# A change to a kernel

A Trainium2 kernel in raw Bass. Each change is traced through the code before it is run; then its result is given, and at the end why.

## The inputs

The reference program's inputs, by name, type and shape:

~~~text
x: float32 [8, 256, 256]
cond_8: float32 [8, 8]
L0_cond_skill_gate: float32 [8, 256, 1024]
L0_cond_skill_up: float32 [8, 256, 1024]
L0_cond_skill_down: float32 [8, 1024, 256]
L0_cond_shared_gate: float32 [256, 1024]
L0_cond_shared_up: float32 [256, 1024]
L0_cond_shared_down: float32 [1024, 256]
L0_attn_in_proj_weight: float32 [768, 256]
L0_attn_in_proj_bias: float32 [768]
L0_attn_out_w: float32 [256, 256]
L0_attn_out_b: float32 [256]
L0_cond2_W_base: float32 [256, 256]
L0_cond2_b_base: float32 [256]
L0_cond2_As: float32 [8, 16, 256]
L0_cond2_Bs: float32 [8, 256, 16]
L0_ffn_Ws1: float32 [256, 1024]
L0_ffn_bs1: float32 [1024]
L0_ffn_Ws2: float32 [512, 256]
L0_ffn_bs2: float32 [256]
L0_ffn_We1: float32 [12, 256, 1536]
L0_ffn_be1: float32 [12, 1536]
L0_ffn_We2: float32 [12, 768, 256]
L0_ffn_be2: float32 [12, 256]
L0_ffn_Wr: float32 [256, 12]
L0_ffn_br: float32 [12]
~~~

## The kernel

This version passes the check below. Parts that the changes do not touch are left out, as marked.

~~~python
from contextlib import ExitStack
import numpy as np
import concourse.bass as bass
from concourse import mybir
F32 = mybir.dt.float32
F32R = mybir.dt.float32r
I32 = mybir.dt.int32
U32 = mybir.dt.uint32
ALU = mybir.AluOpType
ACT = mybir.ActivationFunctionType
AX_X = mybir.AxisListType.X
ds = bass.ds
P = 128
B, S, D = 8, 256, 256
T = B * S
C = D // P
TT = T // P
COND_E, COND_I, COND_K = 8, 1024, 2
PAIR = 2 * P
PIECE = C * PAIR
CHUNK = 3 * PIECE
COND_PAIRS = COND_I // PAIR
MLPS = 1 + COND_K
H, HD = 16, 16
EPS = 1e-3
SG = 4
SGP = S // SG
GRP = 16
NG = SGP // GRP
SGT = SGP * B
LR = 16
LORA_SCALE = 2.0
E, HS, HR = 12, 512, 768
TAU = 1.5
ES = 256
NT = (2 * T + E * (ES - 1)) // ES
SLOTS = NT * ES
# ... lines 38 to 45 stand in the diff
C_IOTA = C_SEG + TT * E
C_J256 = C_IOTA + E
C_TILE = C_J256 + E * 8
C_W = C_TILE + NT * E
V_BQ, V_BK, V_OB, V_BB, V_BA, V_BG, V_W = 0, 2, 4, 6, 8, 12, 16
R_BV, R_BS2, R_BR, R_W = 0, D, 2 * D, 2 * D + E
W_QKV, W_O, W_B, W_A, W_L, W_W = 0, 1536, 2048, 2560, 2816, 3072
class Chip:
    def __init__(self, ins, out):
        self.xT = ins["xT"]
        self.cond_8 = ins["cond_8"]
        self.cond_w = ins["cond_w"]
        self.ffn_w = ins["ffn_w"]
        self.shared_w = ins["shared_w"]
        self.attn_w = ins["attn_w"]
        self.vec = ins["vec"]
        self.rows = ins["rows"]
        self.router = ins["router"]
        self.lora_w = ins["lora_w"]
        self.be1 = ins["be1"]
        self.be2 = ins["be2"]
        self.consts = ins["consts"]
        self.out = out
def stage_cond(nc, k):
    with ExitStack() as ctx:
        def sb(name, shape, dt=F32):
            return ctx.enter_context(nc.sbuf_tensor("a_" + name, shape, dt))
        def ps(name, shape, dt=F32):
            return ctx.enter_context(nc.psum_tensor("a_" + name, shape, dt))
        def sem(name):
            return ctx.enter_context(nc.semaphore("a_" + name))
        RING = 4
        NQ = 2 * MLPS * COND_PAIRS
        BQ = NQ // 2
        XP = COND_PAIRS * COND_K
# ... lines 81 to 139 left out
        def _(sp):
# ... lines 141 to 148 left out
            sp.dma_start(k.vec_sb[:, :], k.vec).then_inc(par_in, 16)
            sp.dma_start(k.rows_sb[:, :], k.rows).then_inc(par_in, 16)
            sp.dma_start(k.head_sb[:, :], k.consts[:, 0:C_HEAD]).then_inc(par_in, 16)
# ... lines 152 to 186 left out
        def _(act):
            act.wait_ge(route, 1)
            act.wait_ge(cond_in, 16)
            act.activation(ex[:, :], cond[:, :], ACT.Exp, bias=neg_top[:, 0:1], accum_out=ex_sum[:, 0:1]).then_inc(exped, 1)
            def weight_heads(slot, raw, landed):
                act.wait_ge(raw_in[raw], landed)
                for i in range(3):
                    act.activation(w_hi[:, slot, i * PIECE:(i + 1) * PIECE],
                                   w_raw[raw][:, i * PIECE:(i + 1) * PIECE], ACT.Copy).then_inc(w_hi_ok, 1)
            def x_heads(half, landed):
                act.wait_ge(x_in[half], landed)
                act.activation(x_hi[half][:, :, :], x_raw[half][:, :, :], ACT.Copy).then_inc(x_hi_ok, 1)
# ... lines 199 to 202 left out
            def step(it, last):
                for q in range(NQ):
                    half, ql = divmod(q, BQ)
# ... lines 206 to 209 left out
                    act.activation(h_hi[q % 2][:, :], hid[q % 2][:, :], ACT.Copy).then_inc(h_hi_ok, 1)
# ... lines 211 to 221 left out
        def _(dve):
# ... lines 223 to 227 left out
            dve.sem_inc(hid_ok, 2)
            dve.sem_inc(c_ok, 2)
# ... lines 230 to 233 left out
            then(dve.tensor_scalar(prob[:, :], ex[:, :], ex_rec[:, 0:1], None, ALU.mult))
# ... lines 235 to 238 left out
            then(dve.tensor_scalar(wk[:, :], top[:, 0:COND_K], pair_rec[:, 0:1], None, ALU.mult))
            then(dve.tensor_scalar(wk1[:, :], wk[:, :], 1.0 / 12, None, ALU.mult))
            then(dve.tensor_scalar(wk[:, :], wk[:, :], 1.0 - 1.0 / 12, None, ALU.mult))
# ... lines 242 to 245 left out
            def weight_tails(slot, raw, heads):
                for i in range(3):
                    dve.wait_ge(w_hi_ok, heads + i + 1)
                    cols = slice(i * PIECE, (i + 1) * PIECE)
# ... lines 250 to 260 left out
            def step(it, last):
                for q in range(NQ):
                    half, ql = divmod(q, BQ)
# ... lines 264 to 267 left out
                    dve.scalar_tensor_tensor(hid[q % 2][:, :], ps_u[q % 2][:, :], w, g_act[q % 2][:, :],
                                             ALU.mult, ALU.mult).then_inc(hid_ok, 1)
# ... lines 270 to 286 left out
        def _(pe):
            pe.sem_inc(down_ok, 2)
# ... lines 289 to 291 left out
            def gate_up(it, q):
                half, ql = divmod(q % NQ, BQ)
# ... lines 294 to 304 left out
                for dst, off in ((ps_g[q % 2], 0), (ps_u[q % 2], PIECE)):
                    for i in range(2):
                        for c in range(C):
                            cols = slice(off + c * PAIR + i * P, off + c * PAIR + (i + 1) * P)
# ... lines 309 to 312 left out
                            mm = pe.matmul(o, wl, x_hi[half][:, c, :], start=False, stop=(c == C - 1))
                mm.then_inc(gu_ok, 1)
            def down(it, q):
                half, ql = divmod(q, BQ)
# ... lines 317 to 320 left out
                for d in range(C):
                    for i in range(2):
                        cols = slice(2 * PIECE + i * D + d * P, 2 * PIECE + i * D + (d + 1) * P)
# ... lines 324 to 326 left out
                        pe.matmul(o, wh, hh, start=(ql == 0 and d == 0 and i == 0), stop=False, skip_group_check=True)
                        pe.matmul(o, wh, hl, start=False, stop=False, skip_group_check=True)
                        mm = pe.matmul(o, wl, hh, start=False, stop=(ql == BQ - 1 and i == 1), skip_group_check=True)
                mm.then_inc(down_ok, 1)
            pe.wait_ge(w_lo_ok, 3 * COND_PAIRS)
            gate_up(0, 0)
            def step(it, last):
                for q in range(NQ):
                    if not (last and q == NQ - 1):
                        gate_up(it, q + 1)
                    down(it, q)
            with pe.Fori(0, STEPS - 1) as it:
                step(it, False)
            step(STEPS - 1, True)
def span(start, n):
    return slice(start, start + n) if isinstance(start, int) else ds(start, n)
def three(pe, o, sh, sl, mh, ml, first, last):
    pe.matmul(o, sh, mh, start=first, stop=False)
    pe.matmul(o, sh, ml, start=False, stop=False)
    return pe.matmul(o, sl, mh, start=False, stop=last)
def stage_attention(nc, k):
    with ExitStack() as ctx:
        def sb(name, shape, dt=F32):
            return ctx.enter_context(nc.sbuf_tensor("b_" + name, shape, dt))
        def ps(name, shape, dt=F32):
            return ctx.enter_context(nc.psum_tensor("b_" + name, shape, dt))
        def sem(name):
            return ctx.enter_context(nc.semaphore("b_" + name))
        ROWS = 32
        NJ = P // ROWS
        NS = NG * NJ
        WN = W_B
        VW = 2 * ROWS
        PW = (W_W - W_B) // BLK
        SW = CHUNK // BLK
# ... lines 362 to 372 stand in the diff
        v_lo = sb("v_lo", [P, NG, H // 2, 2, VW], F32R)
        sm = [sb(f"sm{i}", [P, 4, P]) for i in range(2)]
        sm_hi = [sb(f"sm_hi{i}", [P, 4, P], F32R) for i in range(4)]
        sm_lo = [sb(f"sm_lo{i}", [P, 4, P], F32R) for i in range(4)]
        frame = sb("frame", [P, 2, VW])
        num = sb("num", [P, C, P])
        den = sb("den", [P, C, P])
        rec = sb("rec", [P, C, P])
        an = [sb(f"an{i}", [P, C, P]) for i in range(2)]
        at_hi = sb("at_hi", [P, C, SGT], F32R)
        at_lo = sb("at_lo", [P, C, SGT], F32R)
        o_tmp = [sb(f"o_tmp{i}", [P, SGT]) for i in range(C)]
        ps_a = [ps(f"ps_a{i}", [P, SGT]) for i in range(2)]
        ps_s = [ps(f"ps_s{i}", [P, 4 * P]) for i in range(2)]
        ps_o = [ps(f"ps_o{i}", [VW, NJ, C, P]) for i in range(2)]
        cst_in = sem("cst_in")
        sh_in = sem("sh_in")
        x_in = sem("x_in")
        w_hi_ok = sem("w_hi_ok")
# ... lines 392 to 398 stand in the diff
        c_hi_ok = sem("c_hi_ok")
        c_lo_ok = sem("c_lo_ok")
        pj_ok = sem("pj_ok")
        qk_ok = sem("qk_ok")
        v_ok = sem("v_ok")
        v_hi_ok = sem("v_hi_ok")
        v_lo_ok = sem("v_lo_ok")
        s_ok = sem("s_ok")
        m_ok = sem("m_ok")
        sm_hi_ok = sem("sm_hi_ok")
        sm_lo_ok = sem("sm_lo_ok")
        pv_ok = sem("pv_ok")
        den_ok = sem("den_ok")
        num_ok = sem("num_ok")
        rec_ok = sem("rec_ok")
        n_ok = sem("n_ok")
        ahi_ok = sem("ahi_ok")
        alo_ok = sem("alo_ok")
        op_ok = sem("op_ok")
        o_ok = sem("o_ok")
        x2_ok = sem("x2_ok")
        block = ctx.enter_context(nc.Block())
        @block.sync
        def _(sp):
            sp.dma_start(sh_raw[:, :], k.shared_w[0]).then_inc(sh_in, 16)
            sp.dma_start(k.cst[:, :], k.consts).then_inc(cst_in, 16)
            x_v = k.xT.rearrange("p c (b s) -> p c b s", b=B)
            with sp.Fori(0, SG) as it:
                sp.wait_ge(x2_ok, it * 2 + 2)
                for c in range(C):
                    sp.dma_start(x_raw[:, c, :, :], x_v[:, c, :, ds(it * SGP, SGP)]).then_inc(x_in, 16)
            sp.wait_ge(cst_in, 16)
            sp.wait_ge(late_lo_ok, PW + SW)
            sp.dma_start(sh_raw[:, :], k.shared_w[1]).then_inc(sh_in, 16)
        def grouped(ap):
# ... lines 434 to 438 left out
        def late_piece(i):
            if i < PW:
                cols = slice(i * BLK, (i + 1) * BLK)
                return k.lora_hi[:, cols], k.lora_lo[:, cols], k.attn_raw[:, W_B + i * BLK:W_B + (i + 1) * BLK]
            j, t = divmod(i - PW, SW)
            cols = slice(t * BLK, (t + 1) * BLK)
# ... lines 445 to 447 left out
        def _(pool):
            pool.sem_inc(sm_lo_ok, 2)
            pool.sem_inc(alo_ok, 2)
            pool.wait_ge(zero_ok, 3)
            pool.tensor_scalar(v_lo[:, :, :, :, :].rearrange("p g h o d -> p (g h) (o d)"),
                               frame[:, :, :].rearrange("p o d -> p (o d)").unsqueeze(1).broadcast_to(
                                   [P, NG * H // 2, 2 * VW]), 0.0, None, ALU.mult).then_inc(lo_zero_ok, 1)
            pool.wait_ge(lo_zero_ok, 1)
            def value_tails(it):
                for g in range(NG):
                    pool.wait_ge(v_hi_ok, it * NG + g + 1)
                    for o in range(2):
                        cols = slice(o * HD, (o + 1) * HD)
                        ins = pool.tensor_tensor(v_lo[:, g, :, o, cols], v_raw[:, g, :, o, :],
                                                 v_hi[:, g, :, o, cols].bitcast(F32), ALU.subtract)
                    ins.then_inc(v_lo_ok, 1)
            def attended_tails(it, g):
                pool.wait_ge(ahi_ok, it * NG + g + 1)
                cols = slice(g * P, (g + 1) * P)
                pool.tensor_tensor(at_lo[:, :, cols], an[g % 2][:, :, :], at_hi[:, :, cols].bitcast(F32), ALU.subtract
                                   ).then_inc(alo_ok, 1)
            def step(it, last):
                for n in range(NS):
                    pool.wait_ge(sm_hi_ok, it * NS + n + 1)
                    pool.tensor_tensor(sm_lo[n % 4][:, :, :], sm[n % 2][:, :, :], sm_hi[n % 4][:, :, :].bitcast(F32),
                                       ALU.subtract).then_inc(sm_lo_ok, 1)
                    if n >= NJ and n % NJ == 3:
                        attended_tails(it, n // NJ - 1)
                attended_tails(it, NG - 1)
                if not last:
                    value_tails(it + 1)
            value_tails(0)
            with pool.Fori(0, SG - 1) as it:
                step(it, False)
            step(SG - 1, True)
        @block.scalar
        def _(act):
# ... lines 485 to 498 stand in the diff
                                   ).then_inc(qk_ok, 1)
            def value_heads(it):
                for g in range(NG):
                    act.wait_ge(v_ok, it * NG + g + 1)
                    for o in range(2):
                        ins = act.activation(v_hi[:, g, :, o, o * HD:(o + 1) * HD], v_raw[:, g, :, o, :], ACT.Copy)
                    ins.then_inc(v_hi_ok, 1)
            def numerators(it, g):
                act.wait_ge(pv_ok, it * NS + (g + 1) * NJ + 4)
                act.wait_ge(n_ok, it * NG + g + 1)
                for j in range(NJ):
                    ins = act.activation(num[j * ROWS:(j + 1) * ROWS, :, :],
                                         ps_o[g % 2][0:ROWS, j, :, :], ACT.Copy)
                ins.then_inc(num_ok, 1)
            def attended_heads(it, g):
                act.wait_ge(n_ok, it * NG + g + 2)
                act.activation(at_hi[:, :, g * P:(g + 1) * P], an[g % 2][:, :, :], ACT.Copy).then_inc(ahi_ok, 1)
            def step(it, last):
                for n in range(NS):
# ... lines 518 to 523 stand in the diff
                        attended_heads(it, n // NJ - 1)
                    if not last and n == 1:
                        act.wait_ge(pj_ok, it * 8 + 8)
                        c_heads(it + 1)
                    if last and n < LATE:
                        if n in (PW, PW + SW):
                            act.wait_ge(sh_in, 16 * ((n - PW) // SW + 1))
                        hi, _, raw = late_piece(n)
                        act.activation(hi, raw, ACT.Copy).then_inc(late_hi_ok, 1)
                if not last:
                    queries_keys(it + 1)
                numerators(it, NG - 1)
                attended_heads(it, NG - 1)
                if not last:
                    value_heads(it + 1)
                for e in range(C):
                    act.wait_ge(op_ok, it * 2 + e + 1)
                    act.wait_ge(x2_ok, it * 2 + e + 1)
                    act.activation(o_tmp[e][:, :], ps_a[e][:, :], ACT.Identity, bias=k.vec_sb[:, V_OB + e:V_OB + e + 1]
                                   ).then_inc(o_ok, 1)
            c_heads(0)
# ... lines 545 to 553 stand in the diff
            step(SG - 1, True)
        @block.vector
        def _(dve):
            dve.sem_inc(m_ok, 2)
# ... lines 558 to 569 stand in the diff
                    dve.tensor_tensor(v_raw[:, g, :, :, :].rearrange("p h o d -> p (h o d)"), ps_a[g % 2][:, 0:D],
                                      k.rows_sb[:, R_BV:R_BV + D], ALU.add).then_inc(v_ok, 1)
            def norm(it, g):
                dve.wait_ge(pv_ok, it * NS + (g + 1) * NJ + 4)
                for j in range(NJ):
                    ins = dve.tensor_scalar(den[j * ROWS:(j + 1) * ROWS, :, :],
                                            ps_o[g % 2][ROWS:VW, j, :, :],
                                            EPS, None, ALU.max)
                ins.then_inc(den_ok, 1)
                dve.wait_ge(den_ok, it * NG + g + 3)
                dve.reciprocal(rec[:, :, :], den[:, :, :]).then_inc(rec_ok, 1)
                dve.wait_ge(rec_ok, it * NG + g + 1)
                dve.wait_ge(num_ok, it * NG + g + 3)
                dve.wait_ge(alo_ok, it * NG + g + 1)
                dve.tensor_tensor(an[g % 2][:, :, :], num[:, :, :], rec[:, :, :], ALU.mult).then_inc(n_ok, 1)
            def step(it, last):
                for n in range(NS):
                    dve.wait_ge(s_ok, it * NS + n + 2)
# ... lines 588 to 593 stand in the diff
                        c_tails(it + 1)
                    if last and n < LATE:
# ... lines 596 to 601 stand in the diff
                dve.wait_ge(x_in, it * 32 + 32)
                for e in range(C):
# ... lines 604 to 618 stand in the diff
                dve.memset(frame[:, o, ROWS + o * HD:ROWS + (o + 1) * HD], 1.0).then_inc(zero_ok, 1)
            dve.wait_ge(zero_ok, 3)
            dve.tensor_copy(v_hi[:, :, :, :, :].rearrange("p g h o d -> p (g h) (o d)"),
                            frame[:, :, :].rearrange("p o d -> p (o d)").unsqueeze(1).broadcast_to(
                                [P, NG * H // 2, 2 * VW])).then_inc(ones_ok, 1)
            values(0)
            with dve.Fori(0, SG - 1) as it:
                step(it, False)
            step(SG - 1, True)
        @block.tensor
        def _(pe):
            pe.sem_inc(s_ok, 1)
            pe.sem_inc(pv_ok, 4)
            pe.sem_inc(o_ok, 2)
            pe.sem_inc(num_ok, 2)
            def query_key(it, n):
                e, base = n % 2, (n // 2) * D
                if n < 2:
                    if not (isinstance(it, int) and it == 0):
                        pe.wait_ge(o_ok, it * 2 + n - 1)
                else:
                    pe.wait_ge(qk_ok, it * 4 + n - 1)
                for c in range(C):
                    cols = slice(c * 3 * D + base + e * P, c * 3 * D + base + (e + 1) * P)
                    mm = three(pe, ps_a[n % 2][:, :], w_hi[:, cols], w_lo[:, cols], c_hi[:, c, :], c_lo[:, c, :],
                               c == 0, c == C - 1)
                mm.then_inc(pj_ok, 1)
            def value(it, g):
                if g < 2:
                    pe.wait_ge(qk_ok, it * 4 + g + 3)
                else:
                    pe.wait_ge(v_ok, it * NG + g - 1)
                tok = slice(g * P, (g + 1) * P)
                for c in range(C):
                    cols = slice(c * 3 * D + 2 * D, (c + 1) * 3 * D)
                    mm = three(pe, ps_a[g % 2][:, 0:D], c_hi[:, c, tok], c_lo[:, c, tok], w_hi[:, cols], w_lo[:, cols],
                               c == 0, c == C - 1)
# ... lines 656 to 667 stand in the diff
                g, j = divmod(n, NJ)
                if j == 0:
                    pe.wait_ge(num_ok, it * NG + g + 1)
                    pe.wait_ge(den_ok, it * NG + g + 1)
                    pe.wait_ge(v_lo_ok, it * NG + g + 1)
                pe.wait_ge(sm_lo_ok, it * NS + n + 3)
                for e in range(C):
                    for o in range(2):
                        s, pair = 2 * e + o, e * (H // 4) + j
                        out = ps_o[g % 2][:, j, e, :]
                        vh, vl = v_hi[:, g, pair, o, :], v_lo[:, g, pair, o, :]
                        pe.matmul(out, vh, sm_hi[n % 4][:, s, :], start=(j % 2 == 0 and s == 0), stop=False,
                                  skip_group_check=True)
                        pe.matmul(out, vh, sm_lo[n % 4][:, s, :], start=False, stop=False, skip_group_check=True)
                        mm = pe.matmul(out, vl, sm_hi[n % 4][:, s, :], start=False, stop=(o == 1),
                                       skip_group_check=True)
                mm.then_inc(pv_ok, 1)
            def output(it, last):
                pe.wait_ge(alo_ok, it * NG + NG + 2)
                for e in range(C):
                    if not last:
                        pe.wait_ge(v_ok, it * NG + NG + NG - 1 + e)
                    for c in range(C):
                        cols = slice(W_O + c * D + e * P, W_O + c * D + (e + 1) * P)
                        mm = three(pe, ps_a[e][:, :], w_hi[:, cols], w_lo[:, cols], at_hi[:, c, :], at_lo[:, c, :],
                                   c == 0, c == C - 1)
                    mm.then_inc(op_ok, 1)
            def step(it, last):
                for n in range(NS):
                    scores(it, n)
                    if n >= 2:
                        pv(it, n - 2)
                if not last:
                    pe.wait_ge(c_lo_ok, it * 2 + 4)
                    query_key(it + 1, 0)
                pv(it, NS - 2)
                if not last:
                    query_key(it + 1, 1)
                pv(it, NS - 1)
# ... lines 707 to 724 left out
def stage_lora(nc, k):
    with ExitStack() as ctx:
        def sb(name, shape, dt=F32):
            return ctx.enter_context(nc.sbuf_tensor("c_" + name, shape, dt))
        def ps(name, shape, dt=F32):
            return ctx.enter_context(nc.psum_tensor("c_" + name, shape, dt))
        def sem(name):
            return ctx.enter_context(nc.semaphore("c_" + name))
# ... lines 733 to 778 left out
        def _(pool):
            pool.sem_inc(y_lo_ok, 2)
# ... lines 781 to 787 left out
        def _(act):
            def x_heads(it):
                act.activation(x_hi[:, :, :], x2_of(it), ACT.Copy).then_inc(x_hi_ok, 1)
            def hidden_heads(it):
                act.wait_ge(ha_ok, it * 2 + 2)
                act.activation(ha_hi[:, :], ha[:, :], ACT.Copy).then_inc(ha_hi_ok, 1)
            def outputs(it):
                for o in range(C):
                    act.wait_ge(ym_ok, it * 2 + o + 1)
                    act.wait_ge(y_lo_ok, it * 2 + o + 1)
                    act.activation(y[:, o, :], ps_y[o][:, :], ACT.Identity, bias=k.vec_sb[:, V_BB + o:V_BB + o + 1]
                                   ).then_inc(y_ok, 1)
                for o in range(C):
                    act.wait_ge(y_ok, it * 2 + o + 1)
                    act.activation(k.y_hi[:, o, span(it * BLK, BLK)], y[:, o, :], ACT.Copy).then_inc(y_hi_ok, 1)
# ... lines 803 to 811 left out
        def _(dve):
            R = 4
            dve.sem_inc(lg_ok, 1)
            dve.sem_inc(yn_ok, 2)
# ... lines 816 to 819 left out
            def hidden(it):
                dve.wait_ge(h_ok, it + 1)
                for b in range(2):
                    cols = slice(b * S, (b + 1) * S)
                    dve.tensor_scalar(ha[:, cols], ps_h[:, cols], lora_w[:, span(it * 2 + b, 1)], None, ALU.mult
# ... lines 825 to 831 left out
            def choices(it):
# ... lines 833 to 838 left out
                dve.tensor_scalar(lt[:, :, :], logit[:, :, :], 1.0 / TAU, None, ALU.mult).then_inc(lg_ok, 1)
# ... lines 840 to 858 left out
            dve.tensor_scalar(lora_w[:, :], lora_raw[:, :], LORA_SCALE, None, ALU.mult).then_inc(lw_ok, 1)
# ... lines 860 to 867 left out
        def _(pe):
            def base(it):
                pe.wait_ge(x_lo_ok, it + 1)
                for c in range(C):
                    cols = slice(A0 + c * P, A0 + (c + 1) * P)
                    mm = three(pe, ps_h[:, :], k.lora_hi[:, cols], k.lora_lo[:, cols], x_hi[:, c, :], x_lo[:, c, :],
                               c == 0, c == C - 1)
                mm.then_inc(h_ok, 1)
                for o in range(C):
                    if not (isinstance(it, int) and it == 0):
                        pe.wait_ge(y_ok, it * 2 + o - 1)
                    for c in range(C):
                        cols = slice(c * D + o * P, c * D + (o + 1) * P)
                        mm = three(pe, ps_y[o][:, :], k.lora_hi[:, cols], k.lora_lo[:, cols], x_hi[:, c, :],
                                   x_lo[:, c, :], c == 0, False)
                mm.then_inc(yb_ok, 1)
            def lora(it):
                pe.wait_ge(ha_lo_ok, it + 1)
                for o in range(C):
                    cols = slice(L0 + o * P, L0 + (o + 1) * P)
                    three(pe, ps_y[o][:, :], k.lora_hi[:, cols], k.lora_lo[:, cols], ha_hi[:, :], ha_lo[:, :], False,
                          True).then_inc(ym_ok, 1)
            def finish(it):
                pe.wait_ge(y_ok, it * 2 + 2)
                pe.wait_ge(lg_ok, it + 1)
                for u in range(U):
                    for c in range(C):
                        mm = pe.matmul(ps_l[:, u, :], y[:, c, u * P:(u + 1) * P], router[:, c, :],
                                       start=(c == 0), stop=(c == C - 1))
                mm.then_inc(lm_ok, 1)
                for i in range(2):
                    pe.wait_ge(yn_ok, it * 2 + i + 1)
                    for u in range(2):
                        for c in range(C):
                            tok = slice((2 * i + u) * P, (2 * i + u + 1) * P)
                            mm = pe.transpose(ps_t[i][:, u, c * P:(c + 1) * P], y[:, c, tok],
                                              k.head_sb[:, C_ID:C_ID + P])
                    mm.then_inc(t_ok, 1)
# ... lines 906 to 913 left out
def stage_route(nc, k):
    with ExitStack() as ctx:
        def sb(name, shape, dt=F32):
            return ctx.enter_context(nc.sbuf_tensor("d_" + name, shape, dt))
        def ps(name, shape, dt=F32):
            return ctx.enter_context(nc.psum_tensor("d_" + name, shape, dt))
        def sem(name):
            return ctx.enter_context(nc.semaphore("d_" + name))
        NI = HS // P
        U = BLK // P
        ITP = 2
        cst, vec, rows, one_hot = k.cst, k.vec_sb, k.rows_sb, k.one_hot
# ... lines 926 to 949 left out
        ps_a = [ps(f"ps_a{i}", [P, BLK]) for i in range(2)]
# ... lines 951 to 971 left out
        def _(sp):
# ... lines 973 to 981 left out
            for i in range(2):
                sp.sem_inc(base_out[i], 16)
# ... lines 984 to 1000 left out
        def _(act):
            act.activation(ex[:, :], k.dif[:, :], ACT.Exp).then_inc(exped, 1)
            with act.Fori(0, NB) as it:
                for i in range(NI):
                    act.wait_ge(ag_ok, it * NI + i + 1)
                    act.activation(g_act[i % 2][:, :], ps_g[i % 2][:, :], ACT.Gelu, bias=vec[:, V_BG + i:V_BG + i + 1]
# ... lines 1007 to 1009 left out
                    act.activation(h_hi[i % 2][:, :], hid[i % 2][:, :], ACT.Copy).then_inc(h_hi_ok, 1)
        @block.vector
        def _(dve):
# ... lines 1013 to 1017 left out
            dve.sem_inc(hid_ok, 2)
            dve.sem_inc(base_ok, 2)
# ... lines 1020 to 1023 left out
            then(dve.tensor_tensor(k.gate[1][:, :], ex[:, :], k.gate[0][:, :], ALU.mult))
            dve.wait_ge(ranks, 1)
            then(dve.tensor_copy(tot[:, :, :], ps_r[1][:, :, :].rearrange("p t e -> p e t")))
            then(dve.tensor_tensor_scan(inc[:, :, :].rearrange("p e t -> p (e t)"), cst[:, C_SEG:C_SEG + TT * E],
                                        tot[:, :, :].rearrange("p e t -> p (e t)"), 0.0, ALU.mult, ALU.add))
# ... lines 1029 to 1032 left out
            then(dve.tensor_tensor_scan(tend[:, :], cst[:, C_ONE:C_ONE + E], tiles[:, :], 0.0, ALU.mult, ALU.add))
            then(dve.tensor_tensor(tbeg[:, :], tend[:, :], tiles[:, :], ALU.subtract))
            then(dve.tensor_scalar(sbase[:, :], tbeg[:, :], float(ES), None, ALU.mult))
            then(dve.tensor_tensor(slot[:, :, :], ps_r[0][:, :, :], exc[:, :, :].rearrange("p e t -> p t e"), ALU.add))
            then(dve.tensor_tensor(slot2[:, :, :], slot[:, :, :], sbase[:, :].unsqueeze(1).broadcast_to([P, TT, E]), ALU.add))
            for j in range(2):
                ins = dve.tensor_tensor(mine[j][:, :, :], one_hot[j][:, :, :], slot2[:, :, :], ALU.mult)
# ... lines 1040 to 1049 left out
            with dve.Fori(0, NB) as it:
                for i in range(NI):
                    dve.wait_ge(gelu_ok, it * NI + i + 1)
                    dve.scalar_tensor_tensor(hid[i % 2][:, :], ps_a[i % 2][:, :], vec[:, V_BA + i:V_BA + i + 1],
                                             g_act[i % 2][:, :], ALU.add, ALU.mult).then_inc(hid_ok, 1)
# ... lines 1055 to 1064 left out
        def _(pe):
            pe.sem_inc(down_ok, 2)
            def act_gate(it, i):
                j, t = divmod(i, ITP)
                pe.wait_ge(hid_ok, it * NI + i + 1)
                tok = span((it + i // NI) * BLK, BLK)
                i, j = i % NI, j % (NI // ITP)
                for dst, off in ((ps_a[i % 2], 0), (ps_g[i % 2], PIECE)):
                    for c in range(C):
                        cols = slice(off + c * PAIR + t * P, off + c * PAIR + (t + 1) * P)
                        wh, wl = w_hi[:, j, cols], w_lo[:, j, cols]
                        pe.matmul(dst[:, :], wh, k.y_hi[:, c, tok], start=(c == 0), stop=False)
                        pe.matmul(dst[:, :], wh, k.y_lo[:, c, tok], start=False, stop=False)
                        mm = pe.matmul(dst[:, :], wl, k.y_hi[:, c, tok], start=False, stop=(c == C - 1))
                mm.then_inc(ag_ok, 1)
            def down(it, i):
                j, t = divmod(i, ITP)
                pe.wait_ge(h_lo_ok, it * NI + i + 1)
                cols = slice(2 * PIECE + t * D, 2 * PIECE + (t + 1) * D)
                wh, wl = w_hi[:, j, cols], w_lo[:, j, cols]
                for u in range(U):
                    tok = slice(u * P, (u + 1) * P)
                    hh, hl = h_hi[i % 2][:, tok], h_lo[i % 2][:, tok]
# ... lines 1088 to 1091 left out
                    mm = pe.matmul(o, hl, wh, start=False, stop=last, skip_group_check=True)
                mm.then_inc(down_ok, 1)
            def residual(it):
                pe.wait_ge(x_in, it * 32 + 32)
                pe.wait_ge(base_ok, it * 2 + 2)
                for u in range(U):
                    for c in range(C):
                        mm = pe.matmul(ps_o[u // 2][:, u % 2, c * P:(c + 1) * P], x_raw[:, c, u * P:(u + 1) * P],
                                       cst[:, C_ID:C_ID + P], start=(u % 2 == 0 and c == 0), stop=False,
                                       skip_group_check=True)
                mm.then_inc(res_ok, 1)
# ... lines 1103 to 1118 left out
def stage_experts(nc, k):
    with ExitStack() as ctx:
        def sb(name, shape, dt=F32):
            return ctx.enter_context(nc.sbuf_tensor("e_" + name, shape, dt))
        def ps(name, shape, dt=F32):
            return ctx.enter_context(nc.psum_tensor("e_" + name, shape, dt))
        def sem(name):
            return ctx.enter_context(nc.semaphore("e_" + name))
        NP = FFN_PAIRS
# ... lines 1128 to 1131 left out
        NI = HR // P
# ... lines 1133 to 1147 left out
        ps_a = [ps(f"ps_a{i}", [P, 2, ES]) for i in range(2)]
# ... lines 1149 to 1173 left out
        def _(sp):
            sp.dma_start(ident[:, :], k.consts[:, C_ID:C_ID + P]).then_inc(id_in, 16)
            def tile(it, half):
                t = it * 2 + half
                static = isinstance(it, int)
                tt = slice(t, t + 1) if static else ds(t, 1)
# ... lines 1180 to 1193 left out
        def _(pool):
            pool.sem_inc(yo_free, 2)
            def biases(t, half):
                tt = slice(t, t + 1) if isinstance(t, int) else ds(t, 1)
# ... lines 1198 to 1200 left out
            def store(t, half):
                tt = slice(t, t + 1) if isinstance(t, int) else ds(t, 1)
                pool.dma_start(y_v[:, tt, :, :].rearrange("p o u d -> p (o u) d"), yo[half][:, :, :]).then_inc(y_out, 16)
            def tile(it, half):
# ... lines 1205 to 1208 left out
                pool.sem_inc(yo_free, 1)
# ... lines 1210 to 1220 left out
        def _(act):
            def weight_heads(slot, landed):
                act.wait_ge(raw_in[slot], landed)
                for i in range(3):
                    cols = slice(i * PIECE, (i + 1) * PIECE)
                    act.activation(w_hi[:, slot, cols], w_raw[slot][:, cols], ACT.Copy).then_inc(w_hi_ok, 1)
            def x_heads(it, half):
                act.wait_ge(t_ok, it * 2 + half + 3)
                act.activation(x_hi[half % 2][:, :, :], ps_t[:, :, :], ACT.Copy).then_inc(x_hi_ok, 1)
# ... lines 1230 to 1232 left out
            def step(it, last):
                for q in range(NP if last else NQ):
                    half, j = divmod(q, NP)
# ... lines 1236 to 1238 left out
                    for i in range(2):
                        b = NI + 2 * j + i
                        ins = act.activation(g_act[q % 2][:, i, :], ps_g[q % 2][:, i, :], ACT.Gelu, bias=b1[half][:, b:b + 1])
# ... lines 1242 to 1244 left out
                    act.activation(h_hi[q % 2][:, :, :], hid[q % 2][:, :, :], ACT.Copy).then_inc(h_hi_ok, 1)
# ... lines 1246 to 1254 left out
        def _(dve):
            dve.sem_inc(w_lo_ok, 3 * RING)
            dve.sem_inc(x_lo_ok, 1)
            dve.sem_inc(hid_ok, 2)
            dve.sem_inc(yo_ok, 2)
            def weight_tails(slot, heads):
                for i in range(3):
                    cols = slice(i * PIECE, (i + 1) * PIECE)
# ... lines 1263 to 1272 left out
            def step(it, last):
                for q in range(NP if last else NQ):
                    half, j = divmod(q, NP)
# ... lines 1276 to 1278 left out
                    for i in range(2):
                        b = 2 * j + i
                        ins = dve.scalar_tensor_tensor(hid[q % 2][:, i, :], ps_a[q % 2][:, i, :], b1[half][:, b:b + 1],
                                                       g_act[q % 2][:, i, :], ALU.add, ALU.mult)
# ... lines 1283 to 1299 left out
        def _(pe):
            pe.sem_inc(t_ok, 2)
            pe.sem_inc(down_ok, 2)
            pe.wait_ge(id_in, 16)
            def turn(it, half):
                pe.wait_ge(x_in[half % 2], it * 16 + 16 * (1 + half // 2))
                pe.wait_ge(x_lo_ok, it * 2 + half + 1)
                for u in range(U):
                    for c in range(C):
                        mm = pe.transpose(ps_t[:, c, u * P:(u + 1) * P], x_raw[half % 2][:, u, c * P:(c + 1) * P], ident[:, :])
                mm.then_inc(t_ok, 1)
            def gate_up(it, q):
                half, j = divmod(q, NP)
# ... lines 1313 to 1317 left out
                for dst, off in ((ps_a[q % 2], 0), (ps_g[q % 2], PIECE)):
                    for i in range(2):
                        for c in range(C):
                            cols = slice(off + c * PAIR + i * P, off + c * PAIR + (i + 1) * P)
# ... lines 1322 to 1324 left out
                            mm = pe.matmul(dst[:, i, :], wl, x_hi[x][:, c, :], start=False, stop=(c == C - 1))
                mm.then_inc(ag_ok, 1)
            def down(it, q):
                half, j = divmod(q, NP)
# ... lines 1329 to 1331 left out
                for u in range(U):
                    tok = slice(u * P, (u + 1) * P)
                    for i in range(2):
                        cols = slice(2 * PIECE + i * D, 2 * PIECE + (i + 1) * D)
                        wh, wl = w_hi[:, q, cols], w_lo[:, q, cols]
                        hh, hl = h_hi[q % 2][:, i, tok], h_lo[q % 2][:, i, tok]
# ... lines 1338 to 1340 left out
                        mm = pe.matmul(o, hl, wh, start=False, stop=(j == NP - 1 and i == 1), skip_group_check=True)
                mm.then_inc(down_ok, 1)
# ... lines 1343 to 1355 left out
def stage_combine(nc, k):
    with ExitStack() as ctx:
        def sb(name, shape, dt=F32):
            return ctx.enter_context(nc.sbuf_tensor("f_" + name, shape, dt))
        def sem(name):
            return ctx.enter_context(nc.semaphore("f_" + name))
# ... lines 1362 to 1379 left out
        def _(dve):
            dve.wait_ge(base_in, 16)
            for n in range(TT):
                dve.wait_ge(landed[n], 32)
                dve.scalar_tensor_tensor(part[:, n, :], got[0][:, n, :], k.gate[0][:, n:n + 1], base[:, n, :],
                                         ALU.mult, ALU.add).then_inc(part_ok, 1)
                dve.wait_ge(part_ok, n + 1)
                dve.scalar_tensor_tensor(res[:, n, :], got[1][:, n, :], k.gate[1][:, n:n + 1], part[:, n, :],
                                         ALU.mult, ALU.add).then_inc(res_ok, 1)
# ... lines 1389 to 1396 left out
def program(nc, ins, out):
# ... lines 1398 to 1403 left out
    with ExitStack() as ctx:
        def sb(name, shape, dt=F32):
            return ctx.enter_context(nc.sbuf_tensor(name, shape, dt))
        k.pos = [sb(f"pos{j}", [P, TT], U32) for j in range(2)]
        k.gate = [sb(f"gate{j}", [P, TT]) for j in range(2)]
        k.tile_e = sb("tile_e", [P, NT], I32)
        with ExitStack() as inner:
            def sb(name, shape, dt=F32):
                return inner.enter_context(nc.sbuf_tensor(name, shape, dt))
            k.vec_sb = sb("vec_sb", [P, V_W])
            k.rows_sb = sb("rows_sb", [P, R_W])
            k.head_sb = sb("head_sb", [P, C_HEAD])
            k.attn_raw = sb("attn_raw", [P, W_W])
            k.c_sb = sb("c_sb", [P, B, C, S])
            stage_cond(nc, k)
            k.cst = sb("cst", [P, C_W])
            k.x2 = sb("x2", [P, C, B, S])
            k.lora_hi = sb("lora_hi", [P, W_W - W_B], F32R)
            k.lora_lo = sb("lora_lo", [P, W_W - W_B], F32R)
            k.sh_hi = sb("sh_hi", [P, 2, CHUNK], F32R)
            k.sh_lo = sb("sh_lo", [P, 2, CHUNK], F32R)
            stage_attention(nc, k)
            k.y_nat = sb("y_nat", [P, TT, D])
            k.y_hi = sb("y_hi", [P, C, T], F32R)
            k.y_lo = sb("y_lo", [P, C, T], F32R)
            k.dif = sb("dif", [P, TT])
            k.one_hot = [sb(f"one_hot{i}", [P, TT, E]) for i in range(2)]
            stage_lora(nc, k)
            stage_route(nc, k)
        stage_experts(nc, k)
        stage_combine(nc, k)
def constants():
    a = np.zeros((P, C_W), np.float32)
    a[:, C_ID:C_ID + P] = np.eye(P)
    theta = np.pi / 2 * np.arange(1, B + 1) / B
    ang = np.sin(theta)[:, None] * np.sin(theta)[None] + np.cos(theta)[:, None] * np.cos(theta)[None]
    a[:, C_MASK:C_MASK + P] = np.kron(ang, np.eye(GRP))
    a[:, C_TRI:C_TRI + P] = np.triu(np.ones((P, P)), 1)
# ... lines 1442 to 1449 stand in the diff
def halves(w):
    return w.reshape(C, P, -1).transpose(1, 0, 2)
def packed(**i):
    f = {n: np.asarray(v) for n, v in i.items()}
    cat = lambda *a: np.concatenate([x.reshape(P, -1) for x in a], axis=1)
    def mlp(gate, up, down, pairs):
        out = []
        for j in range(pairs):
            cols = slice(j * PAIR, (j + 1) * PAIR)
            out.append(cat(halves(gate[:, cols]), halves(up[:, cols]), halves(down[cols])))
        return np.stack(out)
    g, u, d = (f["L0_cond_skill_" + n] for n in ("gate", "up", "down"))
    cond = [mlp(g[e], u[e], d[e], COND_PAIRS) for e in range(COND_E)]
    cond.append(mlp(f["L0_cond_shared_gate"], f["L0_cond_shared_up"], f["L0_cond_shared_down"], COND_PAIRS))
    w1, w2 = f["L0_ffn_We1"], f["L0_ffn_We2"]
    col = lambda v: v.reshape(-1, P).T
    qkv_b, bs1, be1 = f["L0_attn_in_proj_bias"], f["L0_ffn_bs1"], f["L0_ffn_be1"]
    bs = f["L0_cond2_Bs"].transpose(0, 2, 1).reshape(P, D)
    rows = np.concatenate([qkv_b[2 * D:], f["L0_ffn_bs2"], f["L0_ffn_br"]])
    arrays = {
        "xT": halves(f["x"].reshape(T, D).T),
        "cond_8": f["cond_8"],
        "cond_w": np.stack(cond),
        "ffn_w": np.stack([mlp(w1[e][:, :HR], w1[e][:, HR:], w2[e], FFN_PAIRS) for e in range(E)]),
        "shared_w": mlp(f["L0_ffn_Ws1"][:, :HS], f["L0_ffn_Ws1"][:, HS:], f["L0_ffn_Ws2"], HS // PAIR),
        "attn_w": cat(halves(f["L0_attn_in_proj_weight"].T), halves(f["L0_attn_out_w"].T),
                      halves(f["L0_cond2_W_base"].T), halves(f["L0_cond2_As"].reshape(P, D).T), bs),
        "vec": cat(col(qkv_b[:D]), col(qkv_b[D:2 * D]), col(f["L0_attn_out_b"]), col(f["L0_cond2_b_base"]),
                   col(bs1[:HS]), col(bs1[HS:])),
        "rows": np.broadcast_to(rows, (P, R_W)),
        "router": halves(f["L0_ffn_Wr"]),
        "lora_w": np.repeat(f["cond_8"].T, LR, axis=0),
        "be1": be1.reshape(E, 2 * HR // P, P).transpose(0, 2, 1),
        "be2": f["L0_ffn_be2"],
        "consts": constants(),
    }
    return {n: np.ascontiguousarray(a) for n, a in arrays.items()}
# ... lines 1487 to 1491 left out
    ins = {n: nc.dram_tensor("in_" + n, a.shape, F32, kind="ExternalInput").ap() for n, a in arrays.items()}
# ... lines 1493 to 1496 left out
~~~

## The check

Each version is built for the chip and then run in the instruction-level simulator with its race detector on. The run must end, and the outputs must be finite and agree with the reference within bounds. A version can fail by a data race, a semaphore race, a deadlock, NaN or inf, wrong values, a read of memory that it has not written, or a refusal by the build. The simulator fills memory that was never written with NaN and refuses most reads of bytes that still belong to an earlier tile.

## Change 1, to the kernel above

~~~diff
--- before.py
+++ after.py
@@ -38,8 +38,8 @@
 FFN_PAIRS = HR // PAIR
 BLK = 512
 NB = T // BLK
-C_ID, C_MASK, C_EVEN, C_ODD = 0, P, 2 * P, 2 * P + 1
-C_HEAD = C_ODD + 1
+C_ID, C_MASK, C_HEADS = 0, P, 2 * P
+C_HEAD = C_HEADS + P // HD
 C_TRI = C_HEAD
 C_ONE = C_TRI + P
 C_SEG = C_ONE + P
@@ -362,11 +362,11 @@
         w_hi = sb("w_hi", [P, WN], F32R)
         w_lo = sb("w_lo", [P, WN], F32R)
         sh_raw = sb("sh_raw", [P, CHUNK])
-        q_bias = sb("q_bias", [P, 2, C])
         c_hi = sb("c_hi", [P, C, SGT], F32R)
         c_lo = sb("c_lo", [P, C, SGT], F32R)
         x_raw = sb("x_raw", [P, C, B, SGP])
-        qeo = sb("qeo", [P, C, 2, SGT])
+        qq = sb("qq", [P, C, SGT])
+        qm = [sb(f"qm{i}", [P, C, 2, P]) for i in range(2)]
         kk = sb("kk", [P, C, SGT])
         v_raw = sb("v_raw", [P, NG, H // 2, 2, HD])
         v_hi = sb("v_hi", [P, NG, H // 2, 2, VW], F32R)
@@ -392,7 +392,7 @@
         w_lo_ok = sem("w_lo_ok")
         late_hi_ok = sem("late_hi_ok")
         late_lo_ok = sem("late_lo_ok")
-        qb_ok = sem("qb_ok")
+        qm_ok = [sem(f"qm{o}_ok") for o in range(2)]
         zero_ok = sem("zero_ok")
         lo_zero_ok = sem("lo_zero_ok")
         ones_ok = sem("ones_ok")
@@ -485,14 +485,21 @@
             def c_heads(it):
                 for c in range(C):
                     act.activation(by_group(c_hi[:, c, :]), block_of(it, c), ACT.Copy).then_inc(c_hi_ok, 1)
+            def masked(it, n):
+                g, j = divmod(n, NJ)
+                head = C_HEADS + 2 * j
+                act.activation(qm[n % 2][:, :, 0, :], qq[:, :, g * P:(g + 1) * P], ACT.Copy,
+                               scale=k.head_sb[:, head:head + 1]).then_inc(qm_ok[0], 1)
             def queries_keys(it):
                 for e in range(C):
                     act.wait_ge(pj_ok, it * 8 + e + 1)
                     act.wait_ge(s_ok, it * NS + 1)
-                    for o in range(2):
-                        ins = act.activation(qeo[:, e, o, :], ps_a[e][:, :], ACT.Relu, bias=q_bias[:, o, e:e + 1],
-                                             scale=k.head_sb[:, C_EVEN + o:C_EVEN + o + 1])
-                    ins.then_inc(qk_ok, 1)
+                    act.wait_ge(qm_ok[1], it * NS + 1)
+                    act.activation(qq[:, e, :], ps_a[e][:, :], ACT.Relu, bias=k.vec_sb[:, V_BQ + e:V_BQ + e + 1]
+                                   ).then_inc(qk_ok, 1)
+                act.wait_ge(qk_ok, it * 4 + 2)
+                masked(it, 0)
+                masked(it, 1)
                 for e in range(C):
                     act.wait_ge(pj_ok, it * 8 + e + 3)
                     act.activation(kk[:, e, :], ps_a[e][:, :], ACT.Relu, bias=k.vec_sb[:, V_BK + e:V_BK + e + 1]
@@ -518,6 +525,9 @@
                     act.wait_ge(m_ok, it * NS + n + 3)
                     act.wait_ge(pv_ok, it * NS + n + 1)
                     act.activation(sm_hi[n % 4][:, :, :], sm[n % 2][:, :, :], ACT.Copy).then_inc(sm_hi_ok, 1)
+                    if n + 2 < NS:
+                        act.wait_ge(s_ok, it * NS + n + 2)
+                        masked(it, n + 2)
                     if n >= NJ and n % NJ == 1:
                         numerators(it, n // NJ - 1)
                     if n >= NJ and n % NJ == 3:
@@ -545,9 +555,8 @@
             for i in range(WN // BLK):
                 cols = slice(i * BLK, (i + 1) * BLK)
                 act.activation(w_hi[:, cols], k.attn_raw[:, cols], ACT.Copy).then_inc(w_hi_ok, 1)
-            act.wait_ge(qb_ok, 2)
+            queries_keys(0)
             act.wait_ge(ones_ok, 1)
-            queries_keys(0)
             value_heads(0)
             with act.Fori(0, SG - 1) as it:
                 step(it, False)
@@ -558,12 +567,23 @@
             dve.sem_inc(n_ok, 1)
             dve.sem_inc(den_ok, 2)
             dve.sem_inc(x2_ok, 2)
+            dve.sem_inc(qm_ok[1], 1)
             mask = k.head_sb[:, C_MASK:C_MASK + P].unsqueeze(1).broadcast_to([P, 4, P])
             def c_tails(it):
                 for c in range(C):
                     dve.wait_ge(c_hi_ok, it * 2 + c + 1)
                     dve.tensor_tensor(by_group(c_lo[:, c, :]), block_of(it, c), by_group(c_hi[:, c, :]).bitcast(F32),
                                       ALU.subtract).then_inc(c_lo_ok, 1)
+            def masked(it, n):
+                g, j = divmod(n, NJ)
+                head = C_HEADS + 2 * j + 1
+                dve.tensor_scalar(qm[n % 2][:, :, 1, :], qq[:, :, g * P:(g + 1) * P], k.head_sb[:, head:head + 1],
+                                  None, ALU.mult).then_inc(qm_ok[1], 1)
+            def first_masked(it):
+                dve.wait_ge(qk_ok, it * 4 + 2)
+                dve.wait_ge(s_ok, it * NS + 1)
+                masked(it, 0)
+                masked(it, 1)
             def values(it):
                 for g in range(NG):
                     dve.wait_ge(pj_ok, it * 8 + g + 5)
@@ -588,6 +608,8 @@
                     dve.wait_ge(sm_lo_ok, it * NS + n + 1)
                     dve.tensor_tensor(sm[n % 2][:, :, :], ps_s[n % 2][:, :].rearrange("p (h t) -> p h t", h=4), mask,
                                       ALU.mult).then_inc(m_ok, 1)
+                    if n + 2 < NS:
+                        masked(it, n + 2)
                     if n >= NJ and n % NJ == 2:
                         norm(it, n // NJ - 1)
                     if not last and n == 3:
@@ -596,6 +618,8 @@
                         dve.wait_ge(late_hi_ok, n + 1)
                         hi, lo, raw = late_piece(n)
                         dve.tensor_tensor(lo, raw, hi.bitcast(F32), ALU.subtract).then_inc(late_lo_ok, 1)
+                if not last:
+                    first_masked(it + 1)
                 norm(it, NG - 1)
                 if not last:
                     values(it + 1)
@@ -604,15 +628,13 @@
                     dve.wait_ge(o_ok, it * 2 + e + 3)
                     dve.tensor_tensor(grouped(k.x2[:, e, :, span(it * SGP, SGP)]), by_group(o_tmp[e][:, :]),
                                       grouped(x_raw[:, e, :, :]), ALU.add).then_inc(x2_ok, 1)
-            for o in range(2):
-                dve.tensor_scalar(q_bias[:, o, :], k.vec_sb[:, V_BQ:V_BQ + C], k.head_sb[:, C_EVEN + o:C_EVEN + o + 1],
-                                  None, ALU.mult).then_inc(qb_ok, 1)
             c_tails(0)
             for i in range(WN // BLK):
                 cols = slice(i * BLK, (i + 1) * BLK)
                 dve.wait_ge(w_hi_ok, i + 1)
                 dve.tensor_tensor(w_lo[:, cols], k.attn_raw[:, cols], w_hi[:, cols].bitcast(F32), ALU.subtract
                                   ).then_inc(w_lo_ok, 1)
+            first_masked(0)
             dve.memset(frame[:, :, :], 0.0).then_inc(zero_ok, 1)
             dve.wait_ge(zero_ok, 1)
             for o in range(2):
@@ -656,12 +678,14 @@
                 mm.then_inc(pj_ok, 1)
             def scores(it, n):
                 g, j = divmod(n, NJ)
-                r, tok = slice(j * ROWS, (j + 1) * ROWS), slice(g * P, (g + 1) * P)
+                tok = slice(g * P, (g + 1) * P)
                 if n == 0:
                     pe.wait_ge(qk_ok, it * 4 + 4)
+                pe.wait_ge(qm_ok[0], it * NS + n + 1)
+                pe.wait_ge(qm_ok[1], it * NS + n + 2)
                 pe.wait_ge(m_ok, it * NS + n + 1)
                 for e in range(C):
-                    mm = pe.matmul(ps_s[n % 2][:, e * 2 * P:(e + 1) * 2 * P], kk[r, e, tok], qeo[r, e, :, tok],
+                    mm = pe.matmul(ps_s[n % 2][:, e * 2 * P:(e + 1) * 2 * P], kk[:, e, tok], qm[n % 2][:, e, :, :],
                                    start=True, stop=True)
                 mm.then_inc(s_ok, 1)
             def pv(it, n):
@@ -1442,8 +1466,7 @@
     a[:, C_ONE:C_ONE + P] = 1
     a[:, C_SEG:C_SEG + TT * E] = np.tile(np.arange(TT) != 0, E)
     a[:, C_IOTA:C_IOTA + E] = np.arange(E)
-    a[:, C_EVEN] = (np.arange(P) // HD) % 2 == 0
-    a[:, C_ODD] = (np.arange(P) // HD) % 2 == 1
+    a[:, C_HEADS:C_HEAD] = np.arange(P)[:, None] // HD == np.arange(P // HD)
     a[:, C_J256:C_J256 + E * 8] = np.tile(np.arange(8) * ES, E)
     a[:, C_TILE:C_TILE + NT * E] = np.repeat(np.arange(NT), E)
     return a
~~~

### Trace

1. The diff in order.
- Constants: `C_EVEN`/`C_ODD` (2 columns) become `C_HEADS` (8 columns). `C_HEAD` goes from 258 to 264 and later offsets move by 6.
- Buffers: `q_bias` and `qeo` go; `qq` [P,2,512] and two `qm` [P,2,2,128] arrive.
- Semaphores: `qb_ok` goes; `qm_ok[0]` and `qm_ok[1]` arrive.
- ScalarE: `masked` writes half 0 of `qm`; `queries_keys` writes `qq`; the step adds `masked(it, n + 2)`; the `qb_ok` wait goes and `queries_keys(0)` moves above the `ones_ok` wait.
- VectorE: `sem_inc(qm_ok[1], 1)`, `masked` for half 1, `first_masked` at the start and at each step's end; the `q_bias` writes go.
- TensorE: `scores` waits on both `qm_ok` and contracts 128 rows instead of 32.
- `constants()`: the new one-hot head columns.

2. Do the constants hold? `np.arange(P)[:, None] // HD == np.arange(P // HD)` is (128, 8), and `C_HEADS:C_HEAD` is 256:264. Shapes match. `head_sb` is loaded from `consts[:, 0:C_HEAD]`, so it holds all 8 columns. The largest index used is `C_HEADS + 2*3 + 1` = 263. Closed.

3. Space during attention, bytes per partition. Outer: pos, gate, tile_e, vec 428; rows 2096; head 1056; attn_raw 12288; c_sb 16384; cst 1144*4 = 4576; x2 16384; lora 8192; sh 24576: 85980. Stage: w 16384, sh_raw 6144, c 8192, x_raw 4096, qq 4096, qm 4096, kk 4096, v_raw 4096, v_hi and v_lo 32768, sm 4096, sm_hi and sm_lo 16384, frame 512, num/den/rec 3072, an 2048, at 8192, o_tmp 4096: 122368. The total is 208348 against the about 208 KiB that the Trainium skill's SBUF page leaves usable. The margin is about 4,500, and `qeo`'s 8192 bytes equal `qq` plus `qm`. Net growth is 32 bytes. Tensor lists of other stages are left out; their growth is 24 or 48 bytes.

4. Is the arithmetic unchanged? Before, rows 32j to 32j+31 were contracted with `qeo`, which was relu((x + b) times an even or odd mask). Now all 128 rows are contracted with relu(x + b) times the column of head 2j+o, which is nonzero only on rows 16(2j+o) to 16(2j+o)+15, inside that same block. The other products are finite times 0. The scale is exactly 0 or 1, and ACTIVATE applies `scale * in` before the function. The result is equal.

5. Shapes: `qm[n % 2][:, :, 0, :]` is [128,2,128], and so is `qq[:, :, g*P:(g+1)*P]`. The matmul has stationary `kk[:, e, tok]` [128,128] and moving `qm[n % 2][:, e, :, :]`, 256 contiguous fp32 columns, into 256 columns of a one-bank `ps_s`. The s = 2e+o column order that `pv` uses is kept. The second `start=True` in the bank clears only bits, and nothing accumulates there afterwards. The VectorE operands and pointer scalar all start at partition 0.

6. Counts on `qm_ok[0]`. Per trip: 2 in `queries_keys` plus n = 0..13 in the step, 16 in all. `scores` waits `it*16+n+1`: 1 for n=0, 16 for n=15, 17 for the next trip's first. Exact. `qm_ok[1]` has a seed of 1 and also 16 per trip; the wait is `it*16+n+2`: 2, 17, 18. Exact. Each semaphore has one incrementing engine.

7. Could the seed of `qm_ok[1]` be confused with a mask's increment? `queries_keys(0)` waits for 1. VectorE's first mask follows `dve.wait_ge(qk_ok, it * 4 + 2)`, whose increments come after that wait passes. Only the seed can satisfy it. On later trips, `(it+1)*16+1` equals the seed plus every mask of the finished trip.

8. Is `qm` overwritten while TensorE reads it? At step n both engines write slot n%2 for n+2. ScalarE waits `s_ok >= it*16+n+2`; with the seed 1, that means `scores(n)` completed. VectorE has the same wait at the top of its step. For n=0, slot 0 is refilled with index 2 after `scores(0)`; for n=13, slot 1 gets index 15. Across trips, `first_masked` and `queries_keys` wait `it*NS + 1`, so scores 14 and 15 of the previous trip are done. The two engines write disjoint halves.

9. Is `qq` rewritten under a reader? VectorE's reads are covered by the wait on `qm_ok[1]`. ScalarE's own mask reads preceded the scores that waited on `qm_ok[0]`, and the `s_ok` wait covers all of those. For read-after-write, ScalarE waits `act.wait_ge(qk_ok, it * 4 + 2)` before masking, which matters since queue order alone is not taken as visibility; VectorE waits the same value. `kk` is rewritten only after that `s_ok` wait, and `scores(it, 0)` waits `qk_ok` for `it*4+4`.

10. Does removing `qb_ok` lose another order? It covered only `q_bias`. The bias now comes from `vec_sb`, whose `V_BK` columns this engine already reads here. `value_heads(0)` still follows the `ones_ok` wait.

11. Can the start lock up? VectorE reaches `first_masked(0)` after `c_tails(0)` and all of `w_lo`. It needs `qk_ok` 2, which needs `pj_ok` 1 and 2 from projections fed by those tails, plus `s_ok` 1 and `qm_ok[1]` 1, both seeded. ScalarE no longer waits for `ones_ok` first; had that order stayed, VectorE would block ahead of the `ones_ok` write. The move closes that cycle. PE's lines before its step loop are left out; nothing printed ties projections 0 and 1 to the frame memsets.

12. Can the middle lock up? `scores(9)` needs masks from both engines at step 7. ScalarE reaches it after `numerators(it, 0)` at step 5, needing pv 3, which TensorE issues after `scores(5)`. VectorE reaches it after `norm(it, 0)` at step 6, needing the same pv plus `num_ok`. `scores(10)` waits behind `attended_heads(it, 0)` at step 7, needing that norm. Every dependency points to earlier scores. Late pieces: VectorE waits for `late_hi_ok` n+1, written by ScalarE in its own step n, after its mask; the step-5 reload needs only five earlier tails.

13. Can the end of a trip lock up? VectorE now blocks in `first_masked(it + 1)` before `norm(it, 3)`. It needs `qk_ok` 4(it+1)+2, hence query projections 0 and 1, which sit among pv 13, 14 and 15. Those need `sm_lo` 14 and tails already issued; of `num_ok`/`den_ok`, pv 12 needs only earlier counts. `qm_ok[1]` was finished at n=13. ScalarE did `queries_keys` before `numerators(it, 3)` already, and the final `norm` also waited for that numerator, so no edge closes a loop. The last trip skips it.

14. Weighing: no fault was found. The riskiest new access is the refill of the two-deep `qm` ring by two engines, closed by the `s_ok >= it*NS+n+2` waits; next is `first_masked` ahead of `norm`, closed by step 13. What remains is the builder's treatment of a Copy with a pointer scale, and PE lines left out. The forecast is a pass.

Verdict before the run: it passes the check (chance of passing: 88 in 100).

### Result

The version passed the check.

## Why change 1 passed

A near version deadlocked:

~~~text
DeadlockException: Deadlock detected!
simulate(): machine quiescent with 18 timeline(s) still parked — deadlock:
  Core 0: DVE waits for ACT, ACT waits for DVE.
  The program has branches, so an instruction said to be still to come may never run.
  Core 0: DVE is stuck at I-4233 (EventSemaphore, just before kernel.py:580): b_qk_ok (Sem142) is 0 and must be >= 2. ACT I-3814 (Activation, kernel.py:498) would add 1, but comes 2 instructions after I-3812, where ACT is stuck; 7 more instructions would add to it.
[cut]
~~~

From that version to this one:

~~~diff
--- before.py
+++ after.py
@@ -556,6 +556,6 @@
                 cols = slice(i * BLK, (i + 1) * BLK)
                 act.activation(w_hi[:, cols], k.attn_raw[:, cols], ACT.Copy).then_inc(w_hi_ok, 1)
+            queries_keys(0)
             act.wait_ge(ones_ok, 1)
-            queries_keys(0)
             value_heads(0)
             with act.Fori(0, SG - 1) as it:
~~~

The easiest place to break was the start. VectorE now runs `first_masked(0)` before it writes `frame` and `v_hi`, and its first line is `dve.wait_ge(qk_ok, it * 4 + 2)`. Only ScalarE's `queries_keys(0)` raises `qk_ok` to 2, and the semaphore has no seed. The line that keeps this right is `queries_keys(0)` standing above `act.wait_ge(ones_ok, 1)`, because VectorE raises `ones_ok` only after `first_masked(0)`.

The near version differs in that order alone. Its message has DVE stuck with `b_qk_ok` at 0 where it must be >= 2, and the increment that would help, ACT I-3814, lies 2 instructions after I-3812, where ACT is stuck. I-3812 is likely the `ones_ok` wait, or a wait standing for it; the part of the message that would name it is cut. Each engine then held the other's increment behind its own wait.

The deciding rule comes from the code and the message: an engine that blocks on a wait does not reach its later increments, so an increment that one engine awaits must not stand behind a wait for an increment that the same engine makes only later. Later trips have no `ones_ok` wait, and the refills of `qm` inside the step wait for `s_ok` at `it * NS + n + 2`, which is `scores(n)` done.

The trace in hindsight. The forecast was right. Step 11 decided it: it named the lock that the order `ones_ok` first would cause, and the near version's run shows just that lock. Recounted: 208348 bytes with about 4,500 spare; 16 increments a trip on each of the two `qm_ok`; waits of 1, 16, 17 and 2, 17, 18; and `s_ok` at 15 for n=13, meaning `scores(13)` done. One remark in step 3 is false: other stages do not all grow by 24 or 48 bytes, since `stage_experts` and `stage_combine` run after the inner buffers are released and by the printed lines grow by 0; nothing turns on it. Step 11 rested partly on the left-out TensorE lines before the step loop, and step 12 on the unprinted value of `LATE`. The pass settles, in the simulator, the doubt over a Copy with a pointer scale and over those left-out lines. It settles nothing on a chip (not run).

To carry over. When a change makes one engine wait early for another's result, list the increments that now stand behind that wait. Check that the other engine does not wait for any of them before producing the result, especially in the start-up code ahead of the loop.
